# A change to a kernel

A Trainium2 kernel in raw Bass. Each change is traced through the code before it is run; then its result is given, and at the end why.

## The inputs

The reference program's inputs, by name, type and shape:

~~~text
L0_attn_x: float32 [8, 512, 256]
L0_attn_W_q: float32 [256, 256]
L0_attn_W_k: float32 [256, 256]
L0_attn_W_v: float32 [256, 256]
L0_attn_W_o: float32 [256, 256]
L0_ffn_gate_w: float32 [16, 256]
L0_ffn_gate_bias: float32 [16]
L0_ffn_Wg: float32 [16, 128, 256]
L0_ffn_Wu: float32 [16, 128, 256]
L0_ffn_Wd: float32 [16, 256, 128]
L0_ffn_Ws_g: float32 [256, 256]
L0_ffn_Ws_u: float32 [256, 256]
L0_ffn_Ws_d: float32 [256, 256]
~~~

## The kernel

This version passes the check below. Parts that the changes do not touch are left out, as marked.

~~~python
import numpy as np
import concourse.bass as bass
from concourse import mybir
from contextlib import ExitStack
B, T, D = 8, 512, 256
P = 128
NT = T // P
KD = D // P
H, DH = 16, 16
HALF = DH // 2
QUADS, PAIRS = H // 4, H // 2
E, FI, TOPK, NG = 16, 128, 4, 4
EPG = E // NG
SHARED = 2
UNITS = SHARED + E
# ... lines 16 to 22 left out
Q_PART = [0, 0, 0, 1, 1, 2]
K_PART = [0, 1, 2, 0, 1, 0]
SLOTS = len(Q_PART)
ROWS = SLOTS * DH
MROWS = ROWS + 3
C_QKV = 0
C_O = C_QKV + KD * 3 * D
C_SG = C_O + KD * D
C_SU = C_SG + KD * D
C_SD = C_SU + KD * D
C_GATE = C_SD + KD * D
C_ALL = C_GATE + KD * E
GU_COLS = KD * FI * 2
EXP_COLS = GU_COLS + D
# ... lines 37 to 40 left out
HEAD_UNIT = 10
GU_SLOT = [(3, 1, 2)[u % 3] if u < HEAD_UNIT else (1, 2)[u % 2] for u in range(UNITS)]
N_S = PAIRS * NT
N_ST = QUADS * NT * 2
N_AV = QUADS * NT
N_STACK = 2 * 2 * SLOTS
S_UNITS = [(pair, qb) for pair in range(PAIRS) for qb in range(NT)]
# ... lines 48 to 79 stand in the diff
    fp32, fp32r, bf16 = mybir.dt.float32, mybir.dt.float32r, mybir.dt.bfloat16
    ALU, ACT, AX = mybir.AluOpType, mybir.ActivationFunctionType, mybir.AxisListType
    ctx = ExitStack()
    with ctx:
        def sb(name, shape, dt=fp32):
            return ctx.enter_context(nc.sbuf_tensor(name, shape, dt))
        def sem(name):
            return ctx.enter_context(nc.semaphore(name))
        part_dram = nc.dram_tensor("part_scratch", (4, P, 3, T), bf16, kind="Internal").ap()
        cw_dram = nc.dram_tensor("cw_scratch", (E, T), fp32, kind="Internal").ap()
        w_hi = sb("w_hi", [P, C_ALL], fp32r)
        w_lo = sb("w_lo", [P, C_ALL], fp32r)
        w_raw = sb("w_raw", [P, E * EXP_COLS])
        gu_hi = sb("gu_hi", [P, 2, 2 * KD * FI], fp32r)
        gu_lo = sb("gu_lo", [P, 2, 2 * KD * FI], fp32r)
        dn_hi = sb("dn_hi", [P, 2, D], fp32r)
        dn_lo = sb("dn_lo", [P, 2, D], fp32r)
# ... lines 97 to 103 left out
        x_ln = sb("x_ln", [P, NT, D])
        xn = x_ln
# ... lines 106 to 109 left out
        xt_hi = sb("xt_hi", [P, KD, T], fp32r)
        xt_lo = sb("xt_lo", [P, KD, T], fp32r)
        rot = sb("rot", [P, 6, T])
        part = sb("part", [P, 2, 2, 3, T], bf16)
        q_st = sb("q_st", [P, H, T], bf16)
# ... lines 115 to 119 left out
        mrow = rot[:, 5, :].bitcast(bf16)[0:12, 0:T]
# ... lines 121 to 124 left out
        ht_hi = sb("ht_hi", [P, KD, T], fp32r)
        ht_lo = sb("ht_lo", [P, KD, T], fp32r)
# ... lines 127 to 149 left out
        ring = [ctx.enter_context(nc.psum_tensor(f"ring{i}", [P, 2, T], fp32)) for i in range(4)]
        O_BANK, M_BANK = ring[3][:, 0, :], ring[3][:, 1, :]
# ... lines 152 to 158 left out
        s_wlo = sem("weights_low")
        s_seen_dve = sem("waited_dve")
        s_seen_pool = sem("waited_pool")
        s_x = sem("x_loaded")
# ... lines 163 to 165 left out
        s_xnT = sem("xn_transposed")
        s_xthi = sem("xt_high")
        s_xtlo = sem("xt_low")
        s_qk = sem("qk_products")
        s_v = sem("v_products")
        s_vsb = sem("v_copied")
# ... lines 172 to 178 left out
        s_stack = sem("stacked")
        s_S = sem("scores")
        s_max = sem("row_maxima")
        s_mp = sem("maxima_split")
        s_mT = sem("maxima_transposed")
        s_mrow = sem("maxima_rows")
        s_mdma = sem("maxima_stacked")
# ... lines 186 to 196 left out
        s_op = sem("o_projected")
        s_x1in = sem("x1_loaded")
        s_ln = sem("ln_steps")
# ... lines 200 to 220 left out
        s_t = sem("silu_times_up")
# ... lines 222 to 230 left out
        def at(b, per_seq, n):
            return b * per_seq + n
        def seq(b):
            return bass.ds(b, 1) if not isinstance(b, int) else slice(b, b + 1)
        def expert(u, col, n):
            c = (u - SHARED) * EXP_COLS + col
            return w_raw[:, c:c + n]
        block = ctx.enter_context(nc.Block())
# ... lines 239 to 247 stand in the diff
            def store_parts(b, n):
                sp.wait_ge(s_plo, at(b, 4, n + 1))
                sp.dma_start(part_dram[n], part[:, n // 2, n % 2, :, :]).then_inc(s_pout[n], 16)
            def stack(b, n):
                dst, parts = ((q_st, Q_PART), (k_st, K_PART))[n // 2]
                sp.wait_ge(s_pout[n], at(b, 16, 16))
                for s in range(SLOTS):
# ... lines 255 to 266 stand in the diff
                sp.wait_ge(s_cwout, at(b, 16, 16))
                for e in range(E):
                    if nxt is not None and 4 <= e < 8:
                        store_parts(nxt, e - 4)
                    if nxt is not None and 6 <= e < 10:
                        if e == 6:
                            sp.wait_ge(s_ST, nxt * N_ST)
                        stack(nxt, e - 6)
# ... lines 275 to 286 stand in the diff
            load_x1(0)
            for e in range(0, E, 4):
                sp.dma_start(w_raw[:, e * EXP_COLS:(e + 4) * EXP_COLS], w_exp[:, e * EXP_COLS:(e + 4) * EXP_COLS]
                             ).then_inc(s_wexp, 16)
            sp.wait_ge(s_wlo, 1)
            for n in range(4):
# ... lines 293 to 305 stand in the diff
            pool.memset(ident[:, :], 0.0).then_inc(s_pool0, 1)
            pool.memset(mask_f, 0.0).then_inc(s_pool0, 1)
            pool.memset(minus_half[:, :], -0.5).then_inc(s_pool0, 1)
# ... lines 309 to 316 left out
            def norm(b):
                pool.wait_ge(s_stat1, at(b, N_STAT, N_STAT))
                pool.tensor_tensor(rstd1[:, :], ve1[:, :], minus_half[:, :], ALU.pow).then_inc(s_pow1, 1)
            def project(b):
                for qk in range(2):
                    ec, os, es, oc = ROT[qk]
                    pool.wait_ge(s_rot, at(b, 8, 4 * qk + 2))
                    pool.tensor_tensor(rot[:, ec, :], rot[:, ec, :], rot[:, os, :], ALU.subtract).then_inc(s_sum, 1)
                    pool.wait_ge(s_rot, at(b, 8, 4 * qk + 4))
# ... lines 326 to 332 stand in the diff
                    diag = prob[:, u % 2, :, 0:P]
                    pool.affine_select(out=diag, in_=diag, compare_op=ALU.is_ge, fill=0.0, base=0,
                                       pattern=[[0, 4], [1, P]], channel_multiplier=-1).then_inc(s_tri, 1)
                for n in range(2):
                    pool.wait_ge(s_lnv, at(b, 2, n + 1))
                    pool.tensor_tensor(rstd2[:, :], ve2[:, :], minus_half[:, :], ALU.pow).then_inc(s_lnr, 1)
            def ffn(b):
# ... lines 340 to 343 left out
                def down_low(u):
                    pool.wait_ge(s_dnhi, at(b, E, u - SHARED + 1))
                    pool.tensor_tensor(dn_lo[:, u % 2, :], expert(u, GU_COLS, D), dn_hi[:, u % 2, :],
                                       ALU.subtract).then_inc(s_dnlo, 1)
                for u in range(UNITS + 1):
                    for v in ((SHARED, SHARED + 1) if u == 0 else (u + 2,)):
                        if SHARED <= v < UNITS and not (u == 1 and v == 3):
# ... lines 351 to 355 left out
            norm(0)
            project(0)
            with pool.Fori(0, B - 1) as i:
                attend(i, i + 1)
                project(i + 1)
                ffn(i)
            attend(B - 1, None)
            ffn(B - 1)
        @block.vector
        def _(dve):
            dve.wait_ge(s_pool0, 8)
            dve.tensor_copy(ident_b[:, :], ident[:, :]).then_inc(s_dve0, 1)
# ... lines 368 to 374 stand in the diff
                for t in range(NT):
                    dve.wait_ge(s_stat1, at(b, N_STAT, t + 1))
                    dve.sem_inc(s_seen_dve, 1)
# ... lines 378 to 383 stand in the diff
                                      ALU.subtract, ALU.mult).then_inc(s_xn, 1)
            def xt_low(b, slot):
                dve.wait_ge(s_xthi, at(b, 1, 1))
                dve.tensor_tensor(xt_lo[:, :, :], slot[:, :, :], xt_hi[:, :, :], ALU.subtract).then_inc(s_xtlo, 1)
            def project(b, first=False):
                if first:
                    dve.wait_ge(s_const, 48)
                cos, sin = rope_t[:, 0, :], rope_t[:, 1, :]
                for qk in range(2):
                    dve.wait_ge(s_qk, at(b, 2, qk + 1))
                    even, odd = ring[1 + qk][:, 0, :], ring[1 + qk][:, 1, :]
                    for n, (src, tab) in enumerate(((even, cos), (odd, sin), (even, sin), (odd, cos))):
                        if qk and n >= 2:
                            dve.wait_ge(s_sum, at(b, 4, n - 1))
                        dve.tensor_tensor(rot[:, ROT[qk][n], :], src, tab, ALU.mult).then_inc(s_rot, 1)
# ... lines 399 to 415 left out
            def row_max(b, n_s, slot):
                dve.wait_ge(s_S, at(b, N_S, n_s + 1))
                pair, qb = S_UNITS[n_s]
                n = (qb + 1) * P
                dve.tensor_reduce(nmax[:, qb, 2 * pair:2 * pair + 2], slot[:, :, 0:n], AX.X, ALU.max,
                                  negate=True).then_inc(s_max, 1)
            def split_max(b, q):
                full = nmax[:, :, 4 * q:4 * q + 4]
                dve.wait_ge(s_max, at(b, N_S, (2 * q + 2) * NT))
                if q:
                    dve.wait_ge(s_mT, at(b, QUADS, q))
                base = 5 * q
                dve.tensor_copy(mpart[:, :, 0, :], full).then_inc(s_mp, 1)
                dve.wait_ge(s_mp, at(b, 5 * QUADS, base + 1))
                dve.tensor_tensor(mres[:, 0, :, :], full, mpart[:, :, 0, :], ALU.subtract).then_inc(s_mp, 1)
                dve.wait_ge(s_mp, at(b, 5 * QUADS, base + 2))
                dve.tensor_copy(mpart[:, :, 1, :], mres[:, 0, :, :]).then_inc(s_mp, 1)
                dve.wait_ge(s_mp, at(b, 5 * QUADS, base + 3))
                dve.tensor_tensor(mres[:, 1, :, :], mres[:, 0, :, :], mpart[:, :, 1, :],
                                  ALU.subtract).then_inc(s_mp, 1)
                dve.wait_ge(s_mp, at(b, 5 * QUADS, base + 4))
                dve.tensor_copy(mpart[:, :, 2, :], mres[:, 1, :, :]).then_inc(s_mp, 1)
            def head_rows(b, q):
                o = M_BANK.rearrange("p (t h c) -> p t h c", t=NT, h=4)
                dve.wait_ge(s_oT, at(b, QUADS, q + 1))
# ... lines 441 to 443 left out
                dve.wait_ge(s_rden, at(b, QUADS, q + 1))
                dst = att[:, :, :].rearrange("p t (h c) -> p t h c", c=DH)[:, :, 4 * q:4 * q + 4, :]
                dve.tensor_tensor(dst, o[:, :, :, 0:DH], rden[:, :, :].unsqueeze(3).to_broadcast([P, NT, 4, DH]),
                                  ALU.mult).then_inc(s_att, 1)
            def ht_low(b, high_sem, low_sem):
                for k in range(KD):
                    dve.wait_ge(high_sem, at(b, KD, k + 1))
                    dve.tensor_tensor(ht_lo[:, k, :], ring[0][:, k, :], ht_hi[:, k, :], ALU.subtract).then_inc(low_sem, 1)
            def statistics(src, step, value, v_sem, total, b):
# ... lines 453 to 457 left out
                    dve.bn_aggr(mv2[:, t, :], st2[:, t, :]).then_inc(step, 1)
                dve.wait_ge(step, at(b, total, value + 2 * NT))
# ... lines 460 to 472 stand in the diff
                        row_max(b, step[1], slot)
                        if step[1] % (2 * NT) == 2 * NT - 1:
                            split_max(b, step[1] // (2 * NT))
# ... lines 476 to 484 stand in the diff
                statistics(lambda t: proj[:, t, :], s_ln, 0, s_lnv, LN_STEPS, b)
                dve.wait_ge(s_lnr, at(b, 2, 1))
                for t in range(NT):
                    dve.tensor_scalar(xn2[:, t, :], proj[:, t, :], mv2[:, t, 0:1], rstd2[:, t:t + 1],
                                      ALU.subtract, ALU.mult).then_inc(s_ln, 1)
                for t in range(NT):
                    dve.wait_ge(s_ln, at(b, LN_STEPS, 2 * NT + t + 1))
                    dve.tensor_tensor(x1[:, t, :], x1[:, t, :], xn2[:, t, :], ALU.add).then_inc(s_ln, 1)
                dve.wait_ge(s_ln, at(b, LN_STEPS, 4 * NT))
                statistics(lambda t: x1[:, t, :], s_ln, 4 * NT, s_lnv, LN_STEPS, b)
                dve.wait_ge(s_lnr, at(b, 2, 2))
                for t in range(NT):
                    dve.tensor_scalar(xn2[:, t, :], x1[:, t, :], mv2[:, t, 0:1], rstd2[:, t:t + 1],
                                      ALU.subtract, ALU.mult).then_inc(s_xn2, 1)
# ... lines 499 to 555 left out
            def ffn(b, nxt):
                ht_low(b, s_hthi, s_htlo)
                if nxt is not None:
                    project(nxt)
                route(b)
                def low(u):
                    dve.wait_ge(s_ahi, at(b, UNITS, u + 1))
                    dve.tensor_tensor(a_lo[:, u % 2, :], act[:, u % 2, :], a_hi[:, u % 2, :],
# ... lines 564 to 571 stand in the diff
                        dve.tensor_tensor(act[:, u % 2, :], silu[:, u % 2, :], ring[GU_SLOT[u]][:, 1, :],
# ... lines 573 to 578 stand in the diff
                        dve.wait_ge(s_cwb[e % 4], at(b, 16 * (E // 4), 16 * (e // 4 + 1)))
                        dve.tensor_tensor(act[:, u % 2, :], act[:, u % 2, :], cwb[:, e % 4, :],
                                          ALU.mult).then_inc(s_a, 1)
                    head(nxt, after)
                    if nxt is not None and PART_UNIT <= u < PART_UNIT + 5:
                        parts_step(nxt, u - PART_UNIT)
                y = ring[0][:, :, :].rearrange("p a (c d) -> p (a c) d", d=D)
                dve.wait_ge(s_d, at(b, UNITS, UNITS))
                dve.tensor_tensor(xn2[:, :, :], y, xn2[:, :, :], ALU.add).then_inc(s_y, 1)
                if nxt is not None:
                    for step in HEAD_LEFT:
                        head(nxt, step)
# ... lines 591 to 594 left out
                    dve.tensor_scalar(xn2[:, t, :], xn2[:, t, :], mv2[:, t, 0:1], rstd2[:, t:t + 1],
                                      ALU.subtract, ALU.mult).then_inc(s_fln, 1)
# ... lines 597 to 604 stand in the diff
                parts_step(0, n)
            for step in HEAD:
                head(0, step)
            with dve.Fori(0, B - 1) as i:
                attend(i, i + 1)
                ffn(i, i + 1)
            attend(B - 1, None)
            ffn(B - 1, None)
        @block.scalar
        def _(act_e):
            act_e.wait_ge(s_small, 16)
            act_e.activation(w_hi[:, :], stage, ACT.Copy).then_inc(s_whi, 1)
            def xt_high(b, slot, first=False):
                act_e.wait_ge(s_xnT, at(b, 1, 1))
                if not first:
                    act_e.wait_ge(s_v, b)
                act_e.activation(xt_hi[:, :, :], slot[:, :, :], ACT.Copy).then_inc(s_xthi, 1)
            def project(b, first=False):
                if first:
                    act_e.wait_ge(s_pool0, 8)
# ... lines 625 to 631 stand in the diff
                if n == 0 and not first:
                    act_e.wait_ge(s_stack, b * N_STACK * 16)
# ... lines 634 to 640 left out
            def maxima_rows(b, q):
                act_e.wait_ge(s_mT, at(b, QUADS, q + 1))
# ... lines 643 to 656 stand in the diff
                        _, q, kb, half = step
                        u, width = q * NT + kb, T - kb * P
                        act_e.wait_ge(s_ST, at(b, N_ST, n_st + 1))
                        if u >= 2 and half == 0:
                            act_e.wait_ge(s_av, at(b, N_AV, u - 1))
                        act_e.activation(prob[:, u % 2, 2 * half:2 * half + 2, 0:width], slot[:, :, 0:width],
                                         ACT.Exp, scale=SCALE).then_inc(s_exp, 1)
                        n_st += 1
                    elif step[0] == "MT":
                        maxima_rows(b, step[1])
                    elif step[0] == "AV" and step[2] == NT - 1:
                        q = step[1]
                        act_e.wait_ge(s_av, at(b, N_AV, (q + 1) * NT))
                        if q:
# ... lines 671 to 677 stand in the diff
                act_e.wait_ge(s_logit, at(b, 1, 1))
                act_e.activation(sc_t[:, :], ring[0][0:E, 0, :], ACT.Sigmoid).then_inc(s_score, 1)
                def gate_up_high(u):
                    act_e.wait_ge(s_gu, at(b, UNITS, u - 1 if u >= 4 else 1))
                    act_e.activation(gu_hi[:, u % 2, :], expert(u, 0, GU_COLS), ACT.Copy).then_inc(s_guhi, 1)
                def down_high(u):
                    if u >= 4:
                        act_e.wait_ge(s_d, at(b, UNITS, u - 1))
                    act_e.activation(dn_hi[:, u % 2, :], expert(u, GU_COLS, D), ACT.Copy).then_inc(s_dnhi, 1)
                def silu_of(u):
                    act_e.wait_ge(s_gu, at(b, UNITS, u + 1))
                    if u >= 2:
                        act_e.wait_ge(s_t, at(b, UNITS, u - 1))
                    act_e.activation(silu[:, u % 2, :], ring[GU_SLOT[u]][:, 0, :], ACT.Silu).then_inc(s_silu, 1)
                def high(u):
                    if u < SHARED:
                        act_e.wait_ge(s_t, at(b, UNITS, u + 1))
                    else:
                        act_e.wait_ge(s_a, at(b, E, u - SHARED + 1))
                    if u >= 2:
                        act_e.wait_ge(s_d, at(b, UNITS, u - 1))
                    act_e.activation(a_hi[:, u % 2, :], act[:, u % 2, :], ACT.Copy).then_inc(s_ahi, 1)
                act_e.wait_ge(s_wexp, 64)
                for u in range(UNITS + 2):
                    if u == SHARED:
                        act_e.wait_ge(s_cwT, at(b, 1, 1))
                        act_e.activation(cw_t[:, :], ring[3][0:E, 0, :], ACT.Copy).then_inc(s_cwrow, 1)
                    if u < UNITS:
                        silu_of(u)
                    if nxt is not None and ("MT", 0) in head_steps(u - 2):
                        maxima_rows(nxt, 0)
                    if 1 <= u <= UNITS:
# ... lines 710 to 713 left out
                    elif 4 <= u + 2 < UNITS:
                        gate_up_high(u + 2)
                    if SHARED <= u - 1 < UNITS:
# ... lines 717 to 723 stand in the diff
            maxima_rows(0, 0)
            with act_e.Fori(0, B - 1) as i:
                attend(i, i + 1)
                project(i + 1)
                ffn(i, i + 1)
            attend(B - 1, None)
            ffn(B - 1, None)
        @block.tensor
        def _(pe):
            pe.wait_ge(s_pool0, 8)
            pe.wait_ge(s_dve0, 2)
            def split_product(dst, l_hi, l_lo, r_hi, r_lo, start, stop, **kw):
                pe.matmul(dst, l_lo, r_hi, start=start, stop=False, **kw)
                pe.matmul(dst, l_hi, r_lo, start=False, stop=False, **kw)
                return pe.matmul(dst, l_hi, r_hi, start=False, stop=stop, **kw)
            def weight(tile, col, k, width, m, n):
                c = col + k * width + m
                return tile[:, c:c + n]
            def transpose_rows(slot, rows):
                for k in range(KD):
                    for t in range(NT):
                        last = pe.transpose(slot[:, k, t * P:(t + 1) * P], rows[:, t, k * P:(k + 1) * P], ident[:, :])
                return last
            def transpose_halves(slot, rows, done):
                for k in range(KD):
                    for t in range(NT):
                        last = pe.transpose(slot[:, k, t * P:(t + 1) * P], rows[:, t, k * P:(k + 1) * P], ident[:, :])
                    last.then_inc(done, 1)
# ... lines 752 to 780 stand in the diff
                for j in range(2):
                    h = 2 * pair + j
                    pe.matmul(slot[:, j, 0:width], q_st[0:ROWS, h, q0:q0 + P], k_st[0:ROWS, h, 0:width],
                              start=True, stop=False)
                    last = pe.matmul(slot[:, j, q0:q0 + P], ident_b[:, :], mask_b[:, :], start=False, stop=True)
                last.then_inc(s_S, 1)
            def maxima_unit(b, q):
                pe.wait_ge(s_mp, at(b, 5 * QUADS, 5 * (q + 1)))
                for qb in range(NT):
                    last = pe.transpose(m_bf[0:12, qb * P:(qb + 1) * P],
                                        mpart[:, qb, :, :].rearrange("p s h -> p (s h)"), ident_b[:, :])
                last.then_inc(s_mT, 1)
# ... lines 793 to 825 stand in the diff
                        if user[r] is not None:
                            pe.wait_ge(*user[r])
                    if kind == "S":
                        score_unit(b, step[1], slot)
                        user[r] = (s_max, at(b, N_S, step[1] + 1))
                    elif kind == "ST":
                        _, q, kb, half = step
                        if kb == 0 and half == 0:
                            pe.wait_ge(s_mdma, at(b, 16 * QUADS, 16 * (q + 1)))
                        for j in range(2):
                            h = 4 * q + 2 * half + j
                            last = pe.matmul(slot[:, j, 0:T - kb * P], k_st[0:MROWS, h, kb * P:(kb + 1) * P],
                                             q_st[0:MROWS, h, kb * P:T], start=True, stop=True)
                        last.then_inc(s_ST, 1)
                        n_st += 1
                        user[r] = (s_exp, at(b, N_ST, n_st))
                    elif kind == "AV":
                        _, q, kb = step
                        u = q * NT + kb
# ... lines 845 to 850 stand in the diff
                        for j in range(4):
                            last = pe.matmul(O_BANK[32 * j:32 * j + 32, kb * P:T], v_sb[:, kb, 4 * q + j, :],
                                             prob[:, u % 2, j, 0:T - kb * P], start=(kb == 0), stop=(kb == NT - 1))
                        last.then_inc(s_av, 1)
                    elif kind == "MT":
                        q = step[1]
                        pe.wait_ge(*m_user)
                        maxima_unit(b, q)
                        m_user = (s_mrow, at(b, QUADS, q + 1))
                    elif kind == "OT":
                        q = step[1]
                        pe.wait_ge(s_o, at(b, QUADS, q + 1))
                        pe.wait_ge(*m_user)
                        for t in range(NT):
# ... lines 865 to 889 stand in the diff
                    g_hi, g_lo = weight(w_hi, C_GATE, k, E, 0, E), weight(w_lo, C_GATE, k, E, 0, E)
                    pe.matmul(ring[0][0:E, 0, :], g_lo, ht_lo[:, k, :], start=(k == 0), stop=False)
                    last = split_product(ring[0][0:E, 0, :], g_hi, g_lo, ht_hi[:, k, :], ht_lo[:, k, :],
                                         False, k == KD - 1)
                last.then_inc(s_logit, 1)
                def scores_to_tokens():
                    pe.wait_ge(s_score, at(b, 1, 1))
                    for t in range(NT):
                        last = pe.matmul(ring[0][:, 1, t * E:(t + 1) * E], sc_t[:, t * P:(t + 1) * P],
# ... lines 899 to 904 stand in the diff
                        pe.wait_ge(s_cwrow, at(b, 1, 1))
                    if u >= 3:
                        before = max(v for v in range(u) if GU_SLOT[v] == GU_SLOT[u])
                        pe.wait_ge(s_t, at(b, UNITS, before + 1))
                    if u >= SHARED:
                        pe.wait_ge(s_gulo, at(b, E, u - SHARED + 1))
                    for n in range(2):
                        if u == 0 and n == 1:
                            scores_to_tokens()
                        for k in range(KD):
                            if u < SHARED:
                                c = (C_SG, C_SU)[n]
                                hi, lo = weight(w_hi, c, k, D, u * P, P), weight(w_lo, c, k, D, u * P, P)
                            else:
                                c = (n * KD + k) * FI
                                hi, lo = gu_hi[:, u % 2, c:c + FI], gu_lo[:, u % 2, c:c + FI]
                            last = split_product(ring[GU_SLOT[u]][:, n, :], hi, lo, ht_hi[:, k, :], ht_lo[:, k, :],
                                                 k == 0, k == KD - 1)
                    last.then_inc(s_gu, 1)
                def down(u):
                    if u == 0:
                        pe.wait_ge(s_route, at(b, ROUTE_STEPS, 1))
                    pe.wait_ge(s_alo, at(b, UNITS, u + 1))
                    if u < SHARED:
                        hi, lo = weight(w_hi, C_SD, u, D, 0, D), weight(w_lo, C_SD, u, D, 0, D)
# ... lines 930 to 932 left out
                    for t in range(NT):
                        tok = slice(t * P, (t + 1) * P)
                        last = split_product(ring[0][:, t // 2, (t % 2) * D:(t % 2 + 1) * D],
                                             a_hi[:, u % 2, tok], a_lo[:, u % 2, tok], hi, lo,
                                             u == 0 and t % 2 == 0, u == UNITS - 1, skip_group_check=True)
                    last.then_inc(s_d, 1)
                gate_up(0)
                gate_up(1)
                for u in range(UNITS):
                    if u + 2 < UNITS:
                        gate_up(u + 2)
                    if u == 0:
                        pe.wait_ge(s_cw, at(b, 1, 1))
                        pe.wait_ge(s_t, at(b, UNITS, 1))
                        for t in range(NT):
                            last = pe.transpose(ring[3][0:E, 0, t * P:(t + 1) * P], cw[:, t, :], ident[:, :])
                        last.then_inc(s_cwT, 1)
                    before, after = head_steps(u) if nxt is not None else (None, None)
                    head(nxt, before)
                    down(u)
                    head(nxt, after)
# ... lines 954 to 966 stand in the diff
N_STAT = 2 * NT + 1
LN_STEPS = 6 * NT
ROUTE_STEPS = 31
FLN = 4 * NT
def pack_small(w_q, w_k, w_v, w_o, gate_w, ws_g, ws_u, ws_d):
    def halves(w):
        pairs = w.reshape(H, HALF, 2, D)
        return [pairs[:, :, 0].reshape(P, D).T, pairs[:, :, 1].reshape(P, D).T]
    def tiles(wt):
        return [wt[k * P:(k + 1) * P] for k in range(KD)]
# ... lines 977 to 981 left out
def pack_experts(wg, wu, wd):
    cols = []
    for e in range(E):
        for w in (wg[e].T, wu[e].T):
            cols += [w[k * P:(k + 1) * P] for k in range(KD)]
        cols.append(wd[e].T)
    return np.ascontiguousarray(np.concatenate(cols, axis=1))
def rope_tables():
    inv = (np.float32(10000.0) ** (np.float32(-2.0) * np.arange(HALF, dtype=np.float32) / np.float32(DH))).astype(np.float32)
    ang = np.arange(T, dtype=np.float32)[None, :] * np.tile(inv, H)[:, None]
# ... lines 992 to 1015 left out
~~~

## The check

Each version is built for the chip and then run in the instruction-level simulator with its race detector on. The run must end, and the outputs must be finite and agree with the reference within bounds. A version can fail by a data race, a semaphore race, a deadlock, NaN or inf, wrong values, a read of memory that it has not written, or a refusal by the build. The simulator fills memory that was never written with NaN and refuses most reads of bytes that still belong to an earlier tile.

## Change 1, to the kernel above

~~~diff
--- before.py
+++ after.py
@@ -48,32 +48,40 @@
 HEAD_S = 2 * 2 * NT
 HEAD = [("S", n) for n in range(HEAD_S)]
 HEAD.insert(2 * NT + 2, ("MT", 0))
+HEAD_SLOT = [3 if i < 2 * (UNITS - 2 - HEAD_UNIT) else (1, 2, 3)[i % 3] for i in range(len(HEAD))]
+def last_head(slot, before=len(HEAD)):
+    return max((i for i in range(before) if HEAD_SLOT[i] == slot), default=None)
 def head_steps(u):
     n = 2 * (u - HEAD_UNIT)
     return [HEAD[i] if 0 <= i < len(HEAD) else None for i in (n, n + 1)]
 HEAD_LEFT = HEAD[2 * (UNITS - HEAD_UNIT):]
+NORM_STEP = 4
+AV_LAG = 2
+S_FROM = 1
+MT_AFTER = (0, 5, 9)
 def attention_plan():
     plan = []
     s_rest = [("S", n) for n in range(HEAD_S, N_S)]
-    for q in range(QUADS):
-        for kb in range(NT):
-            for half in range(2):
-                plan.append(("ST", q, kb, half))
-                if s_rest and (q, kb) != (0, 0):
-                    plan.append(s_rest.pop(0))
-            if kb >= 1:
-                plan.append(("AV", q, kb - 1))
-            elif q >= 1:
-                plan += [("AV", q - 1, NT - 1)]
-            if kb == 1 and q >= 1:
-                plan.append(("OT", q - 1))
-            if q + 1 < QUADS and kb == (0, 2, 1)[q]:
+    for u in range(N_AV):
+        plan.append(("ST", u // NT, u % NT, 0))
+        if s_rest and u >= S_FROM:
+            plan.append(s_rest.pop(0))
+        plan.append(("ST", u // NT, u % NT, 1))
+        if u >= AV_LAG:
+            v = u - AV_LAG
+            plan.append(("AV", v // NT, v % NT))
+            if v % NT == 0 and v:
+                plan.append(("OT", v // NT - 1))
+        if s_rest and u >= S_FROM:
+            plan.append(s_rest.pop(0))
+        for q, after in enumerate(MT_AFTER):
+            if u == after:
                 plan.append(("MT", q + 1))
-        if q == 1:
-            plan.append(("XT",))
-        if q == 0:
-            plan.append(("LN",))
-    plan += [("AV", QUADS - 1, NT - 1), ("OT", QUADS - 1)]
+        if u == 3:
+            plan.append(("LN", 0))
+        if u == 4:
+            plan.append(("LN", 1))
+    plan += [("AV", QUADS - 1, NT - 2), ("AV", QUADS - 1, NT - 1), ("XT",), ("OT", QUADS - 1)]
     return plan
 PLAN = attention_plan()
 def block_kernel(nc, x, w_small, w_exp, rope, ties, bias, out):
@@ -239,9 +247,7 @@
         @block.sync
         def _(sp):
             sp.dma_start(stage, w_small).then_inc(s_small, 16)
-            def load_x(b, first=False):
-                if not first:
-                    sp.wait_ge(s_xnT, b)
+            def load_x(b):
                 sp.dma_start(x_ln[:, :, :], x[seq(b)].rearrange("a (t p) d -> p (a t) d", p=P)).then_inc(s_x, 16)
             def load_x1(b):
                 sp.dma_start(x1[:, :, :], x[seq(b)].rearrange("a (t p) d -> p (a t) d", p=P)).then_inc(s_x1in, 16)
@@ -255,12 +261,6 @@
                     r = s * DH + (n % 2) * HALF
                     by_pair = part_dram[n, :, parts[s], :].rearrange("(h j) t -> j h t", j=HALF)
                     sp.dma_start(dst[r:r + HALF, :, :], by_pair).then_inc(s_stack, 16)
-            def maxima(b, q):
-                sp.wait_ge(s_mrow, at(b, QUADS, q + 1))
-                sp.dma_start(q_st[ROWS:MROWS, 4 * q:4 * q + 4, :], mrow[:, :]).then_inc(s_mdma, 16)
-            def attend(b):
-                for q in range(1, QUADS):
-                    maxima(b, q)
             def ffn(b, nxt):
                 sp.wait_ge(s_cwrow, at(b, 1, 1))
                 sp.dma_start(cw_dram, cw_t[:, :]).then_inc(s_cwout, 16)
@@ -275,12 +275,10 @@
                     if e >= 4:
                         sp.wait_ge(s_a, at(b, E, e - 3))
                     sp.dma_start(cwb[:, e % 4, :], cw_dram[e:e + 1, :].to_broadcast([P, T])).then_inc(s_cwb[e % 4], 16)
-                if nxt is not None:
-                    maxima(nxt, 0)
                 sp.wait_ge(s_fln, at(b, FLN, FLN))
                 sp.dma_start(out[seq(b)].rearrange("a (t p) d -> p (a t) d", p=P), xn2[:, :, :]).then_inc(s_out, 16)
                 sp.wait_ge(s_out, at(b, 16, 16))
-            load_x(0, first=True)
+            load_x(0)
             sp.dma_start(rope_t[:, :, :], rope).then_inc(s_const, 16)
             sp.dma_start(tie_t[:, :], ties).then_inc(s_const, 16)
             sp.dma_start(bias_t[:, :], bias).then_inc(s_const, 16)
@@ -293,13 +291,9 @@
                 store_parts(0, n)
             for n in range(4):
                 stack(0, n)
-            maxima(0, 0)
             with sp.Fori(0, B - 1) as i:
-                load_x(i + 1)
-                attend(i)
                 ffn(i, i + 1)
                 load_x1(i + 1)
-            attend(B - 1)
             ffn(B - 1, None)
         @block.gpsimd
         def _(pool):
@@ -326,7 +320,7 @@
                     pool.tensor_tensor(rot[:, es, :], rot[:, es, :], rot[:, oc, :], ALU.add).then_inc(s_sum, 1)
             def attend(b, nxt):
                 for u in range(N_AV):
-                    if u == NT and nxt is not None:
+                    if u == NORM_STEP and nxt is not None:
                         norm(nxt)
                     pool.wait_ge(s_exp, at(b, N_ST, 2 * u + 2))
                     pool.sem_inc(s_seen_pool, 1)
@@ -368,7 +362,7 @@
             dve.tensor_copy(mask_b[:, :], mask_f).then_inc(s_dve0, 1)
             dve.wait_ge(s_whi, 1)
             dve.tensor_tensor(w_lo[:, :], stage, w_hi[:, :], ALU.subtract).then_inc(s_wlo, 1)
-            def norm(b):
+            def norm_statistics(b):
                 dve.wait_ge(s_x, at(b, 16, 16))
                 for t in range(NT):
                     dve.bn_stats(st1[:, t, :], x_ln[:, t, :]).then_inc(s_stat1, 1)
@@ -378,6 +372,7 @@
                     dve.bn_aggr(mv1[:, t, :], st1[:, t, :]).then_inc(s_stat1, 1)
                 dve.wait_ge(s_stat1, at(b, N_STAT, 2 * NT))
                 dve.tensor_scalar(ve1[:, :], mv1[:, :, 1], EPS, None, ALU.add).then_inc(s_stat1, 1)
+            def norm_rows(b):
                 dve.wait_ge(s_pow1, at(b, 1, 1))
                 for t in range(NT):
                     dve.tensor_scalar(xn[:, t, :], x_ln[:, t, :], mv1[:, t, 0:1], rstd1[:, t:t + 1],
@@ -460,13 +455,13 @@
                 dve.tensor_scalar(ve2[:, :], mv2[:, :, 1], EPS, None, ALU.add).then_inc(v_sem, 1)
             def head(b, step):
                 if step is not None and step[0] == "S":
-                    row_max(b, step[1], ring[3])
+                    row_max(b, step[1], ring[HEAD_SLOT[HEAD.index(step)]])
                     if step[1] % (2 * NT) == 2 * NT - 1:
                         split_max(b, step[1] // (2 * NT))
             def attend(b, nxt):
                 n = 0
                 for step in PLAN:
-                    if step[0] in ("S", "ST", "XT"):
+                    if step[0] in ("S", "ST"):
                         slot = ring[n % 3]
                         n += 1
                     if step[0] == "S":
@@ -476,9 +471,9 @@
                     elif step[0] == "OT":
                         head_rows(b, step[1])
                     elif step[0] == "LN" and nxt is not None:
-                        norm(nxt)
-                    elif step[0] == "XT" and nxt is not None:
-                        xt_low(nxt, slot)
+                        (norm_statistics, norm_rows)[step[1]](nxt)
+                if nxt is not None:
+                    xt_low(nxt, ring[1])
                 ht_low(b, s_athi, s_atlo)
                 proj = ring[0][:, :, :].rearrange("p a (c d) -> p (a c) d", d=D)
                 dve.wait_ge(s_op, at(b, 1, 1))
@@ -564,8 +559,8 @@
                                       ALU.subtract).then_inc(s_alo, 1)
                 for u in range(UNITS + 2):
                     before, after = head_steps(u - 2) if nxt is not None else (None, None)
-                    head(nxt, before)
                     if u < UNITS:
+                        head(nxt, before)
                         if u >= 2:
                             dve.wait_ge(s_alo, at(b, UNITS, u - 1))
                         dve.wait_ge(s_silu, at(b, UNITS, u + 1))
@@ -573,6 +568,8 @@
                                           ALU.mult).then_inc(s_t, 1)
                     if 1 <= u <= UNITS:
                         low(u - 1)
+                    if u >= UNITS:
+                        head(nxt, before)
                     if SHARED <= u < UNITS:
                         e = u - SHARED
                         dve.wait_ge(s_t, at(b, UNITS, u + 1))
@@ -597,8 +594,9 @@
                 for t in range(NT):
                     dve.wait_ge(s_fln, at(b, FLN, 2 * NT + t + 1))
                     dve.tensor_tensor(xn2[:, t, :], xn2[:, t, :], x1[:, t, :], ALU.add).then_inc(s_fln, 1)
-            norm(0)
-            xt_low(0, ring[0])
+            norm_statistics(0)
+            norm_rows(0)
+            xt_low(0, ring[1])
             dve.memset(r_s[:, :, :], 0.0).then_inc(s_y, 1)
             project(0, first=True)
             for n in range(5):
@@ -625,7 +623,7 @@
                 else:
                     act_e.wait_ge(s_av, b * N_AV)
                 act_e.wait_ge(s_v, at(b, 1, 1))
-                v = ring[0][:, :, :].rearrange("p a (c h d) -> p (a c) h d", c=2, h=H)
+                v = ring[3][:, :, :].rearrange("p a (c h d) -> p (a c) h d", c=2, h=H)
                 for t in range(NT):
                     act_e.activation(v_sb[:, t, :, 0:DH], v[:, t, :, :], ACT.Copy).then_inc(s_vsb, 1)
             def parts_step(b, n, first=False):
@@ -643,14 +641,21 @@
                 if q:
                     act_e.wait_ge(s_mdma, at(b, 16 * QUADS, 16 * q))
                 act_e.activation(mrow[:, :], m_bf[0:12, 0:T], ACT.Copy).then_inc(s_mrow, 1)
+                act_e.wait_ge(s_mrow, at(b, QUADS, q + 1))
+                act_e.dma_start(q_st[ROWS:MROWS, 4 * q:4 * q + 4, :], mrow[:, :]).then_inc(s_mdma, 16)
             def ht_high(b, source, high_sem):
                 for k in range(KD):
                     act_e.wait_ge(source, at(b, KD, k + 1))
                     act_e.activation(ht_hi[:, k, :], ring[0][:, k, :], ACT.Copy).then_inc(high_sem, 1)
+            def load_x(b):
+                act_e.wait_ge(s_xnT, b)
+                act_e.dma_start(x_ln[:, :, :], x[seq(b)].rearrange("a (t p) d -> p (a t) d", p=P)).then_inc(s_x, 16)
             def attend(b, nxt):
+                if nxt is not None:
+                    load_x(nxt)
                 n = n_st = 0
                 for step in PLAN:
-                    if step[0] in ("S", "ST", "XT"):
+                    if step[0] in ("S", "ST"):
                         slot = ring[n % 3]
                         n += 1
                     if step[0] == "ST":
@@ -671,7 +676,7 @@
                             act_e.wait_ge(s_oT, at(b, QUADS, q))
                         act_e.activation(o_t[:, :], O_BANK, ACT.Copy).then_inc(s_o, 1)
                     elif step[0] == "XT" and nxt is not None:
-                        xt_high(nxt, slot)
+                        xt_high(nxt, ring[1])
                 ht_high(b, s_aT, s_athi)
             def ffn(b, nxt):
                 ht_high(b, s_hT, s_hthi)
@@ -717,7 +722,7 @@
                         down_high(u - 1)
                     if nxt is not None and PART_UNIT <= u < PART_UNIT + 5:
                         parts_step(nxt, u - PART_UNIT)
-            xt_high(0, ring[0], first=True)
+            xt_high(0, ring[1], first=True)
             project(0, first=True)
             for n in range(5):
                 parts_step(0, n, first=True)
@@ -752,29 +757,25 @@
             def xt(b, slot):
                 pe.wait_ge(s_xn, at(b, NT, NT))
                 transpose_rows(slot, xn).then_inc(s_xnT, 1)
-            def project(b, first=False):
-                if first:
-                    pe.wait_ge(s_wlo, 1)
-                pe.wait_ge(s_xthi, at(b, 1, 1))
+            def qk_products(b, qk):
                 pe.wait_ge(s_xtlo, at(b, 1, 1))
-                for qk in range(2):
-                    for eo in range(2):
-                        m = (2 * qk + eo) * P
-                        for k in range(KD):
-                            last = split_product(ring[1 + qk][:, eo, :],
-                                                 weight(w_hi, C_QKV, k, 3 * D, m, P), weight(w_lo, C_QKV, k, 3 * D, m, P),
-                                                 xt_hi[:, k, :], xt_lo[:, k, :], k == 0, k == KD - 1)
-                    last.then_inc(s_qk, 1)
-                if not first:
-                    pe.wait_ge(s_ln, at(b, LN_STEPS, 0) - (LN_STEPS - 3 * NT))
-                for t in range(NT):
-                    dst = ring[0][:, t // 2, (t % 2) * D:(t % 2 + 1) * D]
+                for eo in range(2):
+                    m = (2 * qk + eo) * P
+                    for k in range(KD):
+                        last = split_product(ring[1 + qk][:, eo, :],
+                                             weight(w_hi, C_QKV, k, 3 * D, m, P), weight(w_lo, C_QKV, k, 3 * D, m, P),
+                                             xt_hi[:, k, :], xt_lo[:, k, :], k == 0, k == KD - 1)
+                last.then_inc(s_qk, 1)
+            def token_product(slot, lhs_hi, lhs_lo, col, width, m):
+                for t in range(NT):
                     tok = slice(t * P, (t + 1) * P)
                     for k in range(KD):
-                        last = split_product(dst, xt_hi[:, k, tok], xt_lo[:, k, tok],
-                                             weight(w_hi, C_QKV, k, 3 * D, 2 * D, D),
-                                             weight(w_lo, C_QKV, k, 3 * D, 2 * D, D), k == 0, k == KD - 1)
-                last.then_inc(s_v, 1)
+                        last = split_product(slot[:, t // 2, (t % 2) * D:(t % 2 + 1) * D],
+                                             lhs_hi[:, k, tok], lhs_lo[:, k, tok], weight(w_hi, col, k, width, m, D),
+                                             weight(w_lo, col, k, width, m, D), k == 0, k == KD - 1)
+                return last
+            def v_products(b):
+                token_product(ring[3], xt_hi, xt_lo, C_QKV, 3 * D, 2 * D).then_inc(s_v, 1)
             def score_unit(b, n_s, slot):
                 pair, qb = S_UNITS[n_s]
                 width, q0 = (qb + 1) * P, qb * P
@@ -793,33 +794,36 @@
             def head(b, step, in_ffn=True):
                 if step is None:
                     return
+                i = HEAD.index(step)
+                slot = HEAD_SLOT[i]
+                before = last_head(slot, i)
+                if i == 0:
+                    pe.wait_ge(s_stack, at(b, N_STACK * 16, N_STACK * 16))
+                if before is not None:
+                    if HEAD[before][0] == "MT":
+                        pe.wait_ge(s_mrow, at(b, QUADS, 1))
+                    else:
+                        pe.wait_ge(s_max, at(b, N_S, HEAD[before][1] + 1))
+                elif in_ffn:
+                    last_gu = max(u for u in range(UNITS) if GU_SLOT[u] == slot)
+                    pe.wait_ge(s_t, at(b - 1, UNITS, last_gu + 1))
+                elif slot == 3:
+                    pe.wait_ge(s_vsb, at(b, NT, NT))
                 if step[0] == "MT":
-                    pe.wait_ge(s_max, at(b, N_S, HEAD[HEAD.index(step) - 1][1] + 1))
                     maxima_unit(b, step[1])
-                    return
-                n_s = step[1]
-                before = HEAD.index(step) - 1
-                if before < 0:
-                    pe.wait_ge(s_stack, at(b, N_STACK * 16, N_STACK * 16))
-                    if in_ffn:
-                        last_gu = max(u for u in range(UNITS) if GU_SLOT[u] == 3)
-                        pe.wait_ge(s_t, at(b - 1, UNITS, last_gu + 1))
-                elif HEAD[before][0] == "MT":
-                    pe.wait_ge(s_mrow, at(b, QUADS, 1))
                 else:
-                    pe.wait_ge(s_max, at(b, N_S, n_s))
-                score_unit(b, n_s, ring[3])
+                    score_unit(b, step[1], ring[slot])
             def attend(b, nxt):
                 n = n_st = 0
                 user = [None] * 3
                 user[0] = (s_y, at(b, 1, 1))
-                m_user = (s_max, at(b, N_S, HEAD_S))
+                user[1] = (s_max, at(b, N_S, HEAD[last_head(1)][1] + 1))
+                user[2] = (s_max, at(b, N_S, HEAD[last_head(2)][1] + 1))
+                m_user = (s_max, at(b, N_S, HEAD[last_head(3)][1] + 1))
+                o_user = m_user
                 for step in PLAN:
                     kind = step[0]
-                    if kind == "XT" and nxt is None:
-                        n += 1
-                        continue
-                    if kind in ("S", "ST", "XT"):
+                    if kind in ("S", "ST"):
                         r = n % 3
                         slot = ring[r]
                         n += 1
@@ -845,6 +849,7 @@
                         pe.wait_ge(s_tri, at(b, N_AV, u + 1))
                         if kb == 0:
                             if u == 0:
+                                pe.wait_ge(*o_user)
                                 pe.wait_ge(s_vsb, at(b, NT, NT))
                             else:
                                 pe.wait_ge(s_o, at(b, QUADS, q))
@@ -865,25 +870,21 @@
                             last = pe.transpose(M_BANK[:, t * P:(t + 1) * P], o_t[:, t * P:(t + 1) * P], ident[:, :])
                         last.then_inc(s_oT, 1)
                         m_user = (s_att, at(b, QUADS, q + 1))
-                    elif kind == "XT":
-                        xt(nxt, slot)
-                        user[r] = (s_xtlo, at(nxt, 1, 1))
+                    elif kind == "XT" and nxt is not None:
+                        pe.wait_ge(*user[1])
+                        xt(nxt, ring[1])
                 pe.wait_ge(s_att, at(b, QUADS, QUADS))
                 pe.wait_ge(*user[0])
                 transpose_halves(ring[0], att, s_aT)
+                if nxt is not None:
+                    qk_products(nxt, 0)
                 pe.wait_ge(s_atlo, at(b, KD, KD))
-                for t in range(NT):
-                    dst = ring[0][:, t // 2, (t % 2) * D:(t % 2 + 1) * D]
-                    tok = slice(t * P, (t + 1) * P)
-                    for k in range(KD):
-                        last = split_product(dst, ht_hi[:, k, tok], ht_lo[:, k, tok],
-                                             weight(w_hi, C_O, k, D, 0, D), weight(w_lo, C_O, k, D, 0, D),
-                                             k == 0, k == KD - 1)
-                last.then_inc(s_op, 1)
+                token_product(ring[0], ht_hi, ht_lo, C_O, D, 0).then_inc(s_op, 1)
+                if nxt is not None:
+                    qk_products(nxt, 1)
+                    v_products(nxt)
             def ffn(b, nxt):
                 pe.wait_ge(s_xn2, at(b, NT, NT))
-                if nxt is not None:
-                    pe.wait_ge(s_vsb, at(nxt, NT, NT))
                 transpose_halves(ring[0], xn2, s_hT)
                 pe.wait_ge(s_htlo, at(b, KD, KD))
                 for k in range(KD):
@@ -899,6 +900,8 @@
                                          ident[0:E, 0:E], start=True, stop=True)
                     last.then_inc(s_scT, 1)
                 def gate_up(u):
+                    if u == 0 and nxt is not None:
+                        pe.wait_ge(s_vsb, at(nxt, NT, NT))
                     if u in (1, 2) and nxt is not None:
                         pe.wait_ge(s_rot, at(nxt, 8, 4 * u))
                     if u == 3:
@@ -954,13 +957,15 @@
                 if nxt is not None:
                     for step in HEAD_LEFT:
                         head(nxt, step)
-            xt(0, ring[0])
-            project(0, first=True)
+            xt(0, ring[1])
+            pe.wait_ge(s_wlo, 1)
+            qk_products(0, 0)
+            qk_products(0, 1)
+            v_products(0)
             for step in HEAD:
                 head(0, step, in_ffn=False)
             with pe.Fori(0, B - 1) as i:
                 attend(i, i + 1)
-                project(i + 1)
                 ffn(i, i + 1)
             attend(B - 1, None)
             ffn(B - 1, None)
~~~

### Trace

1. The diff, in order.
- Constants: `HEAD_SLOT`, `last_head`, and a new `attention_plan` (AV lag 2, S from u=1, MT after u=0, 5, 9, LN split, XT ahead of the last OT).
- SP: the loop's `load_x` and the `maxima` DMAs leave.
- Pool: `NORM_STEP` = 4.
- DVE: `norm` splits; `head` takes `HEAD_SLOT`; `xt_low` on `ring[1]` after the plan; at u >= 18 `head(before)` follows `low`.
- ACT: V read from `ring[3]`; it issues the `s_mdma` and `s_x` DMAs; `xt_high` on `ring[1]`.
- PE: `qk_products`, `token_product`, `v_products`; new waits in `head`; `user[1]`, `user[2]`, `o_user`; the `s_vsb` wait moves to `gate_up(0)`; new prologue.

2. Head slots. HEAD has 17 entries, MT at 10. The bound is 2*(18-2-10) = 12, so entries 0..11 use slot 3, and 12..16 use 1, 2, 3, 1, 2. `GU_SLOT` last uses slot 3 at u=9, slot 1 at u=16, slot 2 at u=17. PE at unit 16 runs `head(HEAD[12])` on `ring[1]`, which waits `s_t` for 17 units. DVE reaches that at its u=16, having needed only HEAD[8] and [9], issued by PE at unit 14. HEAD[13], after `down(16)`, waits `s_t` 18; DVE produces it at u=17 ahead of `low(16)`, which `down(16)` needs anyway. `s_t` also follows SiLU's read, so neither reader is overrun.

3. Can the tail of the FFN cycle? PE unit 17: HEAD[14] (slot 3, predecessor 11 = S10) needs `s_max` 11, given by DVE at u=17. `down(17)` needs `s_alo` 18. DVE at u=18 runs `low(17)` first, then row maxima for HEAD[12], [13], both issued at PE unit 16. HEAD[15] needs S11's maximum (u=18). HEAD[16] needs S12's maximum, also u=18. DVE's u=19 takes HEAD[14], [15], and HEAD_LEFT takes [16] on both engines. Order S0..S15 is kept, so `s_max` counts match.

4. MT 0 in the FFN: HEAD[10] at PE unit 15 waits HEAD[9]'s maximum; `s_mp` 5 came with S7. HEAD[11] waits `s_mrow`; ACT produces it at u=17 after `silu_of(17)`, whose `gate_up(17)` PE issued at the start of unit 15. No circle.

5. The plan by hand. u=0: ST00, ST01, MT1. u=1: ST, S16, ST, S17. S16..S31 fill u=1..8 (16 items). MT2 after u=5 needs S through 23, placed at u=4; MT3 after u=9 needs S31, placed at u=8. ST(q,0) falls at u=4, 8, 12, each after its MT. DVE `split_max(2)` at S23 needs `s_mT` 2 (MT1, u=0), and `split_max(3)` at S31 needs 3 (MT2). These close.

6. Does exp against AV cycle? ACT for unit u waits `s_av` u-1, that is AV(u-2), which PE emits after ST(u,1). With S, the ring order is ST0, S, ST1, S'. ST1(u) reuses the slot of S'(u-1); S(u) that of ST1(u-1); S'(u) that of ST0(u), and stands after AV(u-2). Without S, ST1(u) waits the exp of ST0(u-1), which needs AV(u-3). Nothing waits on an AV not yet emitted. `prob` is double-buffered and the same wait guards its reuse.

7. Slot counting: all three engines drop "XT" from the counted kinds. There are 32 ST plus 16 S = 48 steps. ST00 is slot 0 (`s_y`), ST01 slot 1 (S14's maximum), ST(1,0) slot 2 (S15's maximum): exactly HEAD[15] and HEAD[16]. The first AV writes O_BANK, formerly in score slot 3, and `o_user` waits HEAD[14]'s maximum; MT1 uses the same wait for M_BANK.

8. M_BANK order: MT1, MT2 (u=5), OT0 (v=4, u=6), MT3 (u=9), OT1 (u=10), OT2 (u=14), OT3. Each waits `m_user`: `s_mrow` after an MT, `s_att` after an OT. ACT's o_t copy for q=0 stands at AV(0,3), u=5, before OT0. AV(1,0) waits `s_o`. Closed.

9. The moved DMA: ACT waits its own `s_mrow` before `dma_start`, so the HWDGE read cannot precede the copy's completion. For q >= 1 `s_mdma` 16q guards `mrow`; for q=0 of the next sequence, PE's ST(3) waited on the last DMA and ACT later waited on `s_ST`. Hence one DMA at a time feeds `s_mdma`, satisfying the Trainium skill's DMA page, which says two in flight on one semaphore can satisfy a wait early. The operands are SBUF and a plain copy; that page allows HWDGE from ACT. Rows ROWS:MROWS are disjoint from the stack rows.

10. `load_x` on ACT waits `s_xnT` >= nxt, so transposes of the earlier xn are complete before x_ln is overwritten. `s_x` 16 from SP for sequence 0 precedes that wait through DVE and PE.

11. LN 0 after u=3; Pool meets `norm` before tri(4); DVE reaches LN 0 after S21, for which PE needs only AV(1). LN 1 after u=4 needs Pool's pow, issued before tri(4). PE's S23 needs AV(2), tri(2), already done. No deadlock.

12. XT on `ring[1]`: steps 45..47 are slots 0, 1, 2, so `user[1]` is the exp of ST(15,0). `xt_high` waits `s_xnT` nxt+1 and `s_v` nxt, protecting xt_hi; `xt_low` waits `s_xthi`, and its reuse of xt_lo inherits the same order. DVE runs `xt_low` after `head_rows(3)`, whose OT3 PE issues after XT. `qk_products(nxt,0)` overwrites `ring[1]` only after `s_xtlo`, which covers both readers. QK 1 writes `ring[2]`; the last exp reader precedes tri(15) and AV(15).

13. V now overwrites `ring[3]`. O_BANK's last reader signals `s_o` 4, waited in OT3; M_BANK's signals `s_att` 4, waited before `transpose_halves`. ACT reads V in `project`, before its FFN. `gate_up(0)`, slot 3, waits `s_vsb`; `gate_up(1)` and `(2)` wait `s_rot`. The FFN's write of `ring[0]` follows `s_xn2`, which DVE issues after its `proj` reads, so dropping the old `s_vsb` wait there loses nothing.

14. Prologue: PE, ACT and DVE all use `ring[1]` for sequence 0; `s_wlo` is waited before QK. HEAD[0] waits `s_stack` and `s_vsb`. HEAD[12] and [13] have no own wait, but all 24 stack DMAs follow the rotation reads of rings 1 and 2, so `s_stack` covers them. With `nxt` None, XT, QK and V are skipped alike.

15. Weighing: no fault was found. The riskiest new accesses are the head scores into rings 1 and 2 during the last FFN units, closed by `pe.wait_ge(s_t, at(b - 1, UNITS, last_gu + 1))`; then V into `ring[3]`, closed by `s_o`, `s_att` and the `s_vsb` wait in `gate_up(0)`. Unprinted lines, such as aliases, stay a small remainder. The forecast is a pass.

Verdict before the run: it passes the check (chance of passing: 88 in 100).

### Result

The version passed the check.

## Why change 1 passed

A near version deadlocked:

~~~text
DeadlockException: Deadlock detected!
simulate(): machine quiescent with 15 timeline(s) still parked — deadlock:
  Core 0: PE waits for ACT, ACT waits for PE.
  The program has branches, so an instruction said to be still to come may never run.
  Core 0: PE is stuck at I-2962 (Matmult, kernel.py:782): exponentials (Sem137) is 4 and must be >= 5. ACT I-1962 (Activation, kernel.py:665) adds 1 on each pass of its loop, and ACT is stuck in that loop at I-1996; 63 more instructions would add to it.
[cut]
~~~

From that version to this one:

~~~diff
--- before.py
+++ after.py
@@ -64,8 +64,8 @@
     s_rest = [("S", n) for n in range(HEAD_S, N_S)]
     for u in range(N_AV):
-        for half in range(2):
-            plan.append(("ST", u // NT, u % NT, half))
-            if s_rest and u >= S_FROM:
-                plan.append(s_rest.pop(0))
+        plan.append(("ST", u // NT, u % NT, 0))
+        if s_rest and u >= S_FROM:
+            plan.append(s_rest.pop(0))
+        plan.append(("ST", u // NT, u % NT, 1))
         if u >= AV_LAG:
             v = u - AV_LAG
@@ -73,4 +73,6 @@
             if v % NT == 0 and v:
                 plan.append(("OT", v // NT - 1))
+        if s_rest and u >= S_FROM:
+            plan.append(s_rest.pop(0))
         for q, after in enumerate(MT_AFTER):
             if u == after:
~~~

The plan could most easily have broken where the second score of a round meets the AV lag. At u=2 the counted steps take slots ST0 = 0, S18 = 1, ST1 = 2, S19 = 0. S19 therefore waits for the exp of ST0 in the same round, `s_exp` 5. ACT runs that exp only after `act_e.wait_ge(s_av, at(b, N_AV, u - 1))`, that is after AV(0). In the passing plan AV(0) is appended before the second `plan.append(s_rest.pop(0))`, so PE issues it before it waits.

The near version put that score inside `for half in range(2)`, ahead of `if u >= AV_LAG`. PE then waited for `s_exp` 5 before AV(0), while ACT waited for AV(0). The message fits: PE is stuck at a Matmult with "exponentials" at 4, needing 5, and "ACT waits for PE". The output is cut; that ACT's stuck instruction I-1996 is the `s_av` wait, and that the Matmult is S19's, is likely rather than named.

The rule comes from the code's own waits: an engine must not wait, ahead of issuing an instruction, for a result that needs that instruction.

On a chip. No chip run of this version is shown, and a pass in the simulator leaves that open.

The trace in hindsight. The forecast was right. Step 6 decided it: "S'(u) that of ST0(u), and stands after AV(u-2)" is exactly what the near version lacked. Step 15 ranked the head scores in rings 1 and 2 and V in `ring[3]` as riskiest instead. Step 2 is false in "having needed only HEAD[8] and [9]": at DVE u=16, `head(nxt, before)` takes HEAD[8] before `s_t` 17, while HEAD[9] is `after`, handled later; the earlier entries HEAD[0] to [7] were needed too. Its conclusion stands. The result settles, for the simulator, the step 15 doubt about unprinted aliases.

To carry over. When a schedule's steps rotate over a few slots, work out which step last used each slot and check that its release does not need a step placed later on the waiting engine. A moved line inside one round can decide it.
